# A change to a kernel

A Trainium2 kernel in Tile for eight cores. Each change is traced through the code before it is run; then its result is given, and at the end why.

## The inputs

From the reference program:

~~~python
kernel_name = 'mk_conv_seq_d2_conv_nchw512_80eca2'
~~~

The reference program's inputs, by name, type and shape, before any split over the cores:

~~~text
x: bfloat16 [8, 512, 32, 32]
L0_conv_Wq: bfloat16 [512, 512]
L0_conv_bq: bfloat16 [512]
L0_conv_Wk: bfloat16 [512, 512]
L0_conv_bk: bfloat16 [512]
L0_conv_Wv: bfloat16 [512, 512]
L0_conv_bv: bfloat16 [512]
L0_conv_Wo: bfloat16 [512, 512]
L0_conv_bo: bfloat16 [512]
L0_conv_gamma: bfloat16 [512]
L0_conv_beta: bfloat16 [512]
L1_conv_gamma: bfloat16 [512]
L1_conv_beta: bfloat16 [512]
L1_conv_w_qkv: bfloat16 [1536, 512]
L1_conv_b_qkv: bfloat16 [1536]
L1_conv_w_proj: bfloat16 [512, 512]
L1_conv_b_proj: bfloat16 [512]
~~~

## The kernel

This version passes the check below.

~~~python
import contextlib
import concourse.bass as bass
import concourse.tile as tile
from concourse import mybir
from concourse.libnrt import PhysicalAddress, get_dma_mask_from_physical, logical_to_physical_core_id
from concourse.masks import make_identity
BF = mybir.dt.bfloat16
F32 = mybir.dt.float32
ALU = mybir.AluOpType
ACTF = mybir.ActivationFunctionType
AX = mybir.AxisListType
ET = mybir.EngineType
EPS = 1e-5
def input_shard_spec():
    return {"x": (("core_a", "core_b", "hbm"), None, None, None)}
def kernel(tc, ins, outs):
    nc = tc.nc
    out = outs[0]
    V, S, G, T = nc.vector, nc.scalar, nc.gpsimd, nc.tensor
    groups = [list(range(8))]
    with tc.sbuf_pool(name="const", bufs=1) as cp, tc.sbuf_pool(name="work", bufs=2) as wp:
        with tc.sbuf_pool(name="l0", bufs=1) as lp:
            xs = lp.tile([128, 4, 1024], BF, name="xs")
            xv = ins["x"][0].rearrange("(k p) h w -> p k (h w)", p=128)
            for k in range(4):
                (nc.sync if k % 2 == 0 else nc.scalar).dma_start(out=xs[:, k, :], in_=xv[:, k, :])
            wnat = {}
            for i, n in enumerate(("Wv", "Wq", "Wk", "Wo")):
                w = lp.tile([128, 4, 512], BF, name="n" + n)
                (nc.sync if i % 2 == 0 else nc.scalar).dma_start(
                    out=w[:], in_=ins["L0_conv_" + n].rearrange("(k p) o -> p k o", p=128))
                wnat[n] = w
            ident = cp.tile([128, 128], BF, name="ident")
            make_identity(nc, ident[:])
            S.preload_act_table_set("natural_log_exp_and_others")
            epst = cp.tile([128, 1], F32, name="epst")
            V.memset(epst[:], EPS)
            wz = cp.tile([128, 512], BF, name="wz")
            V.memset(wz[:], 0.0)
            with tc.psum_pool(name="pw", bufs=1) as pw:
                pwt = pw.tile([128, 512], F32, name="pwt")
                for _ in range(4):
                    T.matmul(pwt[:], lhsT=wz[:, 0:128], rhs=wz[:], start=True, stop=True)
            xT = lp.tile([128, 8, 514], BF, name="xT")
            V.memset(xT[:, :, 0:2], 1.0)
            xh = cp.tile([128, 4, 3], BF, name="xh")
            V.memset(xh[:], 0.0)
            lrow = lp.tile([128, 512], BF, name="lrow")
            V.memset(lrow[:], 0.0)
            rrow = lp.tile([128, 512], BF, name="rrow")
            V.memset(rrow[:], 0.0)
            rsc = cp.tile([128, 1], F32, name="rsc")
            vecs = [("L0_conv_bk", 4), ("L0_conv_gamma", 4), ("L0_conv_beta", 4),
                    ("L1_conv_gamma", 4), ("L1_conv_beta", 4), ("L1_conv_b_proj", 4), ("L1_conv_b_qkv", 12)]
            bq2 = lp.tile([2, 512], BF, name="bq2")
            V.memset(bq2[:], 0.0)
            bv2 = lp.tile([2, 512], BF, name="bv2")
            G.dma_start(out=bq2[1:2, :], in_=ins["L0_conv_bq"][:].unsqueeze(0))
            G.dma_start(out=bv2[:], in_=ins["L0_conv_bv"][:].unsqueeze(0).to_broadcast([2, 512]))
            vrow = lp.tile([36, 128], BF, name="vrow")
            vo = {}
            off = 0
            for n, c in vecs:
                G.dma_start(out=vrow[off:off + c, :], in_=ins[n].rearrange("(k p) -> k p", p=128))
                vo[n] = off
                off += c
            wq1 = cp.tile([128, 12, 512], BF, name="wq1")
            wqv = ins["L1_conv_w_qkv"].rearrange("(k p) o -> p k o", p=128)
            for i in range(3):
                nc.sync.dma_start(out=wq1[:, 4 * i:4 * i + 4, :], in_=wqv[:, 4 * i:4 * i + 4, :])
            wp1 = cp.tile([128, 4, 512], BF, name="wp1")
            nc.scalar.dma_start(out=wp1[:], in_=ins["L1_conv_w_proj"].rearrange("(k p) o -> p k o", p=128))
            identp = lp.tile([128, 896], BF, name="identp")
            G.memset(identp[:], 0.0)
            G.tensor_copy(identp[:, 384:512], ident[:])
            bmask = lp.tile([128, 2, 64], BF, name="bmask")
            G.memset(bmask[:], 1.0)
            G.affine_select(out=bmask[:], in_=bmask[:], compare_op=ALU.is_ge, fill=0.0, base=0,
                            pattern=[[-64, 2], [0, 64]], channel_multiplier=1)
            G.affine_select(out=bmask[:], in_=bmask[:], compare_op=ALU.is_ge, fill=0.0, base=63,
                            pattern=[[64, 2], [0, 64]], channel_multiplier=-1)
            G.memset(rsc[:], 1024.0)
            G.affine_select(out=rsc[:], in_=rsc[:], compare_op=ALU.is_ge, fill=1.0, base=-1,
                            pattern=[[0, 1]], channel_multiplier=1)
            vaug = cp.tile([128, 8, 8, 65], BF, name="vaug")
            G.memset(vaug[:, :, :, 64:65], 1.0)
            gavg = cp.tile([128, 8, 16], F32, name="gavg")
            G.memset(gavg[:], 1.0 / 16.0)
            G.affine_select(out=gavg[:], in_=gavg[:], compare_op=ALU.is_ge, fill=0.0, base=0,
                            pattern=[[-16, 8], [0, 16]], channel_multiplier=1)
            G.affine_select(out=gavg[:], in_=gavg[:], compare_op=ALU.is_ge, fill=0.0, base=15,
                            pattern=[[16, 8], [0, 16]], channel_multiplier=-1)
            y = cp.tile([128, 4, 1024], BF, name="y")
            wT = cp.tile([128, 4, 1536], BF, name="wT")
            wpT = cp.tile([128, 4, 512], BF, name="wpT")
            vcol = cp.tile([128, 36], F32, name="vcol")
            vcolb = cp.tile([128, 36], BF, name="vcolb")
            every = [cp.tile([128, 8, 24], F32, name=f"every{g}") for g in range(2)]
            st = cp.tile([128, 4, 2, 6], F32, name="st")
            def col(n, i=0, c=4):
                o = vo[n] + i
                return vcol[:, o:o + c]
            def colb(n, i=0, c=1):
                o = vo[n] + i
                return vcolb[:, o:o + c]
            def rsqrt_eps(dst, var):
                S.activation(out=dst, in_=var, func=ACTF.Ln, bias=epst[:])
                S.activation(out=dst, in_=dst, func=ACTF.Exp, scale=-0.5)
            cnt = [0]
            def evac(dst, src, e=None):
                cnt[0] += 1
                if e is V or (e is None and cnt[0] % 2):
                    V.tensor_copy(dst, src)
                else:
                    S.copy(dst, src)
            with tc.psum_pool(name="ptr", bufs=3) as ptr:
                def transp(dst, src_fn, n=4, e=None):
                    pt = ptr.tile([128, 1024], BF, name="pt")
                    for i in range(n):
                        T.transpose(pt[:, i * 128:(i + 1) * 128], src_fn(i), ident[:])
                    evac(dst, pt[:, :n * 128], e)
                wvT = lp.tile([128, 4, 512], BF, name="wvT")
                wqT = lp.tile([128, 4, 512], BF, name="wqT")
                woT = lp.tile([128, 4, 512], BF, name="woT")
                gsb = lp.tile([128, 4, 512], BF, name="gsb")
                with tc.psum_pool(name="pg", bufs=1) as pg:
                    gps = [pg.tile([128, 129 + 128 * i if i < 3 else 512], F32, name=f"g{i}") for i in range(4)]
                    xh3 = pg.tile([128, 1], F32, name="xh3")
                    for i in range(4):
                        pt = ptr.tile([128, 1024], BF, name="pt")
                        for j in range(8):
                            T.transpose(pt[:, j * 128:(j + 1) * 128], xs[:, i, j * 128:(j + 1) * 128], ident[:])
                        for g in range(2):
                            evac(xT[:, 4 * g:4 * g + 4, 2 + i * 128:130 + i * 128],
                                 pt[:, 512 * g:512 * g + 512].rearrange("p (a b) -> p a b", a=4))
                        for j in range(8):
                            T.matmul(gps[i][:], lhsT=xT[:, j, 2 + i * 128:130 + i * 128],
                                     rhs=xT[:, j, (2 if i == 3 else 1):130 + 128 * i], start=j == 0, stop=j == 7)
                            if i == 3:
                                T.matmul(xh3[:], lhsT=xT[:, j, 2 + i * 128:130 + i * 128], rhs=xT[:, j, 1:2],
                                         start=j == 0, stop=j == 7)
                        o = 0 if i == 3 else 1
                        evac(gsb[:, i, 0:128 * (i + 1)], gps[i][:, o:o + 128 * (i + 1)])
                        V.tensor_copy(xh[:, i, 1:2], xh3[:] if i == 3 else gps[i][:, 0:1])
                    for i in range(4):
                        transp(wvT[:, i, :], lambda e: wnat["Wv"][:, e, i * 128:(i + 1) * 128])
                    for i in range(4):
                        transp(wqT[:, i, :], lambda e: wnat["Wq"][:, e, i * 128:(i + 1) * 128])
                    for j in range(3):
                        transp(gsb[:, j, (j + 1) * 128:512], lambda i: gsb[:, j + 1 + i, j * 128:(j + 1) * 128], n=3 - j)
                with tc.psum_pool(name="pm", bufs=4) as pm, tc.psum_pool(name="pm2", bufs=1) as pm2:
                    t1 = lp.tile([128, 4, 512], BF, name="t1")
                    for o in range(4):
                        ps = pm.tile([128, 512], F32, name="ps")
                        for k in range(4):
                            T.matmul(ps[:], lhsT=gsb[:, k, o * 128:(o + 1) * 128], rhs=wvT[:, k, :],
                                     start=k == 0, stop=k == 3)
                        evac(t1[:, o, :], ps[:])
                    pv = ptr.tile([128, 1024], BF, name="pt")
                    T.transpose(pv[:, 0:36], vrow[:], ident[0:36, 0:36])
                    V.tensor_copy(vcol[:], pv[:, 0:36])
                    V.tensor_copy(vcolb[:], pv[:, 0:36])
                    ps = pm.tile([128, 512], F32, name="ps")
                    for k in range(4):
                        T.matmul(ps[0:2, :], lhsT=xh[:, k, 1:3], rhs=wqT[:, k, :], start=k == 0, stop=k == 3)
                    V.tensor_tensor(out=lrow[0:2, :], in0=ps[0:2, :], in1=bq2[:], op=ALU.add)
                    ps = pm.tile([128, 512], F32, name="ps")
                    for k in range(4):
                        T.matmul(ps[0:2, :], lhsT=xh[:, k, 0:2], rhs=wvT[:, k, :], start=k == 0, stop=k == 3)
                    V.scalar_tensor_tensor(out=rrow[0:2, :], in0=bv2[:], scalar=rsc[0:2, :], in1=ps[0:2, :],
                                           op0=ALU.mult, op1=ALU.add)
                    for i in range(4):
                        transp(woT[:, i, :], lambda c: wnat["Wo"][:, c, i * 128:(i + 1) * 128])
                    bsb = lp.tile([128, 4, 512], BF, name="bsb")
                    c1 = cp.tile([128, 4], BF, name="c1")
                    mbd = lp.tile([128, 4, 128], BF, name="mbd")
                    pc = pm2.tile([128, 8], F32, name="pc")
                    for p in range(4):
                        q = slice(p * 128, (p + 1) * 128)
                        psm = pm.tile([128, 512], F32, name="ps")
                        for k in range(4):
                            T.matmul(psm[:, 0:128], lhsT=wqT[:, k, q], rhs=t1[:, k, q], start=k == 0, stop=False)
                        T.matmul(psm[:, 0:128], lhsT=lrow[:, q], rhs=rrow[:, q], start=False, stop=True)
                        V.tensor_tensor(out=mbd[:, p, :], in0=psm[:, 0:128], in1=bmask[:].rearrange("p a b -> p (a b)"), op=ALU.mult)
                    for p in range(4):
                        ps = pm.tile([128, 512], F32, name="ps")
                        T.matmul(ps[:], lhsT=mbd[:, p, :], rhs=wnat["Wk"][:, p, :], start=True, stop=True)
                        evac(bsb[:, p, :], ps[:])
                        T.matmul(pc[:, p:p + 1], lhsT=mbd[:, p, :], rhs=colb("L0_conv_bk", p), start=True, stop=True)
                    V.tensor_copy(c1[:], pc[:, 0:4])
                    at = lp.tile([128, 4, 512], BF, name="at")
                    for o in range(4):
                        ps = pm.tile([128, 512], F32, name="ps")
                        for p in range(4):
                            T.matmul(ps[:], lhsT=bsb[:, p, o * 128:(o + 1) * 128], rhs=woT[:, p, :],
                                     start=p == 0, stop=p == 3)
                        V.tensor_tensor(out=at[:, o, :], in0=ps[:], in1=identp[:, 384 - 128 * o:896 - 128 * o], op=ALU.add)
                    for c in range(4):
                        for p in range(4):
                            T.matmul(pc[:, 4 + c:5 + c], lhsT=woT[:, p, c * 128:(c + 1) * 128], rhs=c1[:, p:p + 1],
                                     start=p == 0, stop=p == 3)
                    cvec = cp.tile([128, 4], F32, name="cvec")
                    V.tensor_copy(cvec[:], pc[:, 4:8])
                    mv = cp.tile([128, 4, 2], F32, name="mv")
                    md = cp.tile([128, 4], F32, name="md")
                    gmv = cp.tile([128, 4, 2], F32, name="gmv")
                    sm = cp.tile([128, 8, 4], F32, name="sm")
                    rstd, a_, d_, t0, gv, grs, t_, dz = (sm[:, i, :] for i in range(8))
                    pr = cp.tile([128, 2, 4], F32, name="pr")
                    mz = cp.tile([128, 2, 4], F32, name="mz")
                    me = cp.tile([128, 2, 2, 2], F32, name="me")
                    gm = cp.tile([128, 4], F32, name="gm")
                    sd = cp.tile([128, 2, 4], F32, name="sd")
                    xn = cp.tile([128, 4, 1024], BF, name="xn")
                    def y_part(c, h):
                        ps = pm.tile([128, 512], F32, name="ps")
                        for k in range(4):
                            T.matmul(ps[:], lhsT=at[:, k, c * 128:(c + 1) * 128], rhs=xs[:, k, h * 512:(h + 1) * 512],
                                     start=k == 0, stop=k == 3)
                        V.bn_stats(out=st[:, c, h, :], in_=ps[:])
                        S.activation(out=y[:, c, h * 512:(h + 1) * 512], in_=ps[:], func=ACTF.Identity,
                                     bias=cvec[:, c:c + 1])
                        if h:
                            stm = st[:, c, :, :].rearrange("p a (b e) -> p (a b) e", b=2)[:, :, 1]
                            V.tensor_scalar(out=stm, in0=stm, scalar1=cvec[:, c:c + 1], scalar2=None, op0=ALU.add)
                    def exchange(xc, g):
                        inc = xc.remote_dma_broadcast_einops(
                            every[g][:], st[:, 2 * g:2 * g + 2, :, :].rearrange("p a b c -> p (a b c)"),
                            remote_sem=xc.sems[g], repeat="R p f -> S p R f")
                        xc.wait_inc(xc.sems[g], inc, acquire=[every[g][:]])
                    def local_stats(g):
                        for c in (2 * g, 2 * g + 1):
                            V.bn_aggr(out=mv[:, c, :], in_=st[:, c, :, :].rearrange("p a b -> p (a b)"))
                    def norm1(g):
                        q = slice(2 * g, 2 * g + 2)
                        ev = every[g][:].rearrange("p r (c f) -> p r c f", c=2)
                        for c in range(2):
                            V.bn_aggr(out=gmv[:, 2 * g + c, :], in_=ev[:, :, c, :])
                        rsqrt_eps(rstd[:, q], gmv[:, q, 1])
                        V.tensor_tensor(out=md[:, q], in0=mv[:, q, 0], in1=gmv[:, q, 0], op=ALU.subtract)
                    def norm2(g):
                        q = slice(2 * g, 2 * g + 2)
                        V.tensor_tensor(out=a_[:, q], in0=rstd[:, q], in1=col("L0_conv_gamma")[:, q], op=ALU.mult)
                        V.tensor_tensor(out=pr[:, 0, q], in0=md[:, q], in1=a_[:, q], op=ALU.mult)
                        V.tensor_tensor(out=pr[:, 1, q], in0=a_[:, q], in1=a_[:, q], op=ALU.mult)
                        V.tensor_tensor(out=t0[:, q], in0=gmv[:, q, 0], in1=a_[:, q], op=ALU.mult)
                        V.tensor_tensor(out=me[:, g, 0, :], in0=pr[:, 0, q], in1=col("L0_conv_beta")[:, q], op=ALU.add)
                        V.tensor_tensor(out=mz[:, 1, q], in0=pr[:, 1, q], in1=mv[:, q, 1], op=ALU.mult)
                        V.tensor_tensor(out=d_[:, q], in0=col("L0_conv_beta")[:, q], in1=t0[:, q], op=ALU.subtract)
                        V.tensor_tensor(out=mz[:, 0, q], in0=me[:, g, 0, :], in1=me[:, g, 0, :], op=ALU.mult)
                        V.tensor_tensor(out=sd[:, 0, q], in0=a_[:, q], in1=col("L1_conv_gamma")[:, q], op=ALU.mult)
                        V.tensor_tensor(out=me[:, g, 1, :], in0=mz[:, 0, q], in1=mz[:, 1, q], op=ALU.add)
                    def norm3(g, pgn):
                        q = slice(2 * g, 2 * g + 2)
                        T.matmul(pgn[:, 0:4], lhsT=gavg[:].rearrange("p a b -> p (a b)"),
                                 rhs=me[:, g, :, :].rearrange("p a b -> p (a b)"), start=True, stop=True)
                        V.tensor_copy(gm[:, q], pgn[:, 0:2])
                        V.tensor_tensor(out=t0[:, q], in0=gm[:, q], in1=gm[:, q], op=ALU.mult)
                        V.tensor_tensor(out=sd[:, 1, q], in0=d_[:, q], in1=gm[:, q], op=ALU.subtract)
                        V.tensor_tensor(out=gv[:, q], in0=pgn[:, 2:4], in1=t0[:, q], op=ALU.subtract)
                        V.tensor_tensor(out=sd[:, 1, q], in0=sd[:, 1, q], in1=col("L1_conv_gamma")[:, q], op=ALU.mult)
                        V.tensor_scalar(out=gv[:, q], in0=gv[:, q], scalar1=0.0, scalar2=None, op0=ALU.max)
                        rsqrt_eps(grs[:, q], gv[:, q])
                    def norm4(g):
                        q = slice(2 * g, 2 * g + 2)
                        V.tensor_tensor(out=sd[:, :, q], in0=sd[:, :, q], in1=grs[:, q].unsqueeze(1).to_broadcast([128, 2, 2]), op=ALU.mult)
                        V.tensor_tensor(out=t_[:, q], in0=sd[:, 1, q], in1=col("L1_conv_beta")[:, q], op=ALU.add)
                    def xn_part(e, k, h):
                        hs = slice(h * 512, (h + 1) * 512)
                        if e is S:
                            S.activation(out=xn[:, k, hs], in_=y[:, k, hs], func=ACTF.Identity, scale=sd[:, 0, k:k + 1],
                                         bias=t_[:, k:k + 1])
                        else:
                            e.tensor_scalar(out=xn[:, k, hs], in0=y[:, k, hs], scalar1=sd[:, 0, k:k + 1],
                                            scalar2=t_[:, k:k + 1], op0=ALU.mult, op1=ALU.add)
                    def wt_tr(i, g, e):
                        transp(wT[:, i, g * 512:(g + 1) * 512], lambda b: wq1[:, 4 * g + b, i * 128:(i + 1) * 128], e=e)
                    def dummy(n):
                        pw = pm.tile([128, 512], F32, name="ps")
                        for _ in range(n):
                            T.matmul(pw[:], lhsT=wz[:, 0:128], rhs=wz[:], start=True, stop=True)
                    pgn0 = pm2.tile([128, 8], F32, name="pc")
                    order = tc.manual_schedule(engines={ET.PE, ET.Activation, ET.DVE})
                    order.__enter__()
                    with tc.collective(replica_groups=groups, shared_outs=[every[0][:], every[1][:]], sems=2) as xc:
                        for c in range(2):
                            for h in range(2):
                                y_part(c, h)
                        exchange(xc, 0)
                        y_part(2, 0)
                        local_stats(0)
                        y_part(2, 1)
                        y_part(3, 0)
                        norm1(0)
                        y_part(3, 1)
                        exchange(xc, 1)
                    norm2(0)
                    for i, g in ((0, 1), (1, 1), (0, 0)):
                        wt_tr(i, g, S)
                    dummy(4)
                    norm3(0, pgn0)
                    local_stats(1)
                    wt_tr(1, 0, V)
                    dummy(1)
                    wt_tr(0, 2, S)
                    dummy(1)
                    wt_tr(1, 2, S)
                    dummy(4)
                    norm4(0)
                    norm1(1)
                    xn_part(V, 0, 0)
                    xn_part(V, 1, 0)
                    norm2(1)
        chunks = [(0, 512), (512, 256), (768, 256)]
        qsb = cp.tile([128, 4, 1024], BF, name="qsb")
        ksb = cp.tile([128, 4, 1024], BF, name="ksb")
        aT = cp.tile([128, 4, 1024], BF, name="aT")
        a_sb = cp.tile([128, 8, 512], BF, name="a_sb")
        o_sb = cp.tile([128, 8, 512], BF, name="o_sb")
        ov = out.rearrange("b (k p) h w -> p b k (h w)", p=128)
        with tc.psum_pool(name="psS", bufs=3, reuse_waits="tile") as psS, tc.psum_pool(name="psM", bufs=2, reuse_waits="tile") as psM, \
                tc.sbuf_pool(name="pp", bufs=2, reuse_waits="tile") as ppool, \
                tc.sbuf_pool(name="l1", bufs=1, reuse_waits="tile") as l1, contextlib.ExitStack() as es:
            rcv = l1.tile([128, 8, 7, 512], BF, name="rcv")
            cc = es.enter_context(tc.collective(replica_groups=groups, shared_outs=[rcv[:]], sems=8))
            def qk_mm(ps, w, p, h, ks):
                for k in ks:
                    T.matmul(ps, lhsT=wT[:, k, 512 * w + p * 128:512 * w + (p + 1) * 128],
                             rhs=xn[:, k, h * 512:(h + 1) * 512], start=k == 0, stop=k == 3)
            def qk_out(ps, w, p, h, e=V):
                o = vo["L1_conv_b_qkv"] + 4 * w + p
                if e is S:
                    S.activation(out=(qsb, ksb)[w][:, p, h * 512:(h + 1) * 512], in_=ps, func=ACTF.Identity, bias=vcol[:, o:o + 1])
                    return
                V.tensor_scalar(out=(qsb, ksb)[w][:, p, h * 512:(h + 1) * 512], in0=ps, scalar1=vcol[:, o:o + 1],
                                scalar2=None, op0=ALU.add)
            def qk_group(w, p, h):
                ps = psM.tile([128, 512], F32, name="ps")
                qk_mm(ps[:], w, p, h, range(4))
                qk_out(ps[:], w, p, h)
            def v_mm(ps, s, ks):
                for k in ks:
                    T.matmul(ps, lhsT=xn[:, k, s * 128:(s + 1) * 128], rhs=wT[:, k, 1024:1536], start=k == 0, stop=k == 3)
            def v_out(ps, s):
                V.tensor_copy(vaug[:, s, :, 0:64], ps.rearrange("p (a b) -> p a b", a=8))
            def v_group(s):
                ps = psM.tile([128, 512], F32, name="ps")
                v_mm(ps[:], s, range(4))
                v_out(ps[:], s)
            P = {}
            def s_batch(p, ch, b):
                t0_, n = chunks[ch]
                m = 512 // n
                if (p, ch) not in P:
                    P[p, ch] = ppool.tile([128, 8, 2, 512], BF, name="P")
                slots = []
                for i in range(2):
                    s0 = (2 * b + i) * m
                    ps = psS.tile([128, 2, 512], F32, name="s")
                    for j in range(m):
                        for r in range(2):
                            q = slice(64 * r, 64 * r + 64)
                            T.matmul(ps[:, r, j * n:(j + 1) * n], lhsT=ksb[q, p, (s0 + j) * 128:(s0 + j + 1) * 128],
                                     rhs=qsb[q, p, t0_:t0_ + n], start=True, stop=True)
                    slots.append((s0, ps))
                for s0, ps in slots:
                    S.activation(out=P[p, ch][:, s0:s0 + m, :, 0:n].rearrange("p s r n -> p r s n"),
                                 in_=ps[:].rearrange("p r (s n) -> p r s n", n=n), func=ACTF.Exp, scale=0.125)
            av = {}
            def av_count(ch):
                return 2 * chunks[ch][1] // 128
            def av_group(p, ch, g):
                t0_, n = chunks[ch]
                m = n // 128
                r, tt = g // m, g % m
                first, last = (tt == 0, tt == m - 1) if m == 4 else (g == 0, g == 2 * m - 1)
                if first:
                    av[0] = psM.tile([128, 512], F32, name="ps")
                i = tt if m == 4 else g
                ap = av[0]
                for s in range(8):
                    T.matmul(ap[:, i * 65:(i + 1) * 65], lhsT=P[p, ch][:, s, r, tt * 128:(tt + 1) * 128],
                             rhs=vaug[:, s, 2 * p + r, :], start=s == 0, stop=s == 7)
                if last:
                    j = i + 1
                    a = ap[:, 0:j * 65].rearrange("p (t c) -> p t c", c=65)
                    rc = wp.tile([128, 4, 1], F32, name="rc")
                    V.reciprocal(rc[:, 0:j, :], a[:, :, 64:65])
                    tt0 = t0_ // 128
                    if m == 4:
                        V.tensor_tensor(out=a_sb[:, tt0:tt0 + m, (2 * p + r) * 64:(2 * p + r + 1) * 64],
                                        in0=a[:, :, 0:64], in1=rc[:, 0:j, :].to_broadcast([128, j, 64]), op=ALU.mult)
                    else:
                        V.tensor_tensor(out=a_sb[:, tt0:tt0 + m, p * 128:(p + 1) * 128].rearrange("p t (r c) -> p r t c", r=2),
                                        in0=a[:, :, 0:64].rearrange("p (r t) c -> p r t c", r=2),
                                        in1=rc[:, 0:j, :].to_broadcast([128, j, 64]).rearrange("p (r t) c -> p r t c", r=2),
                                        op=ALU.mult)
            def at_group(ch, *ks):
                t0_, n = chunks[ch]
                pt = psM.tile([128, 1024], BF, name="ps")
                for j, k in enumerate(ks):
                    for t in range(n // 128):
                        o = j * n + t * 128
                        T.transpose(pt[:, o:o + 128], a_sb[:, t0_ // 128 + t, k * 128:(k + 1) * 128], ident[:])
                V.tensor_copy(aT[:, ks[0]:ks[-1] + 1, t0_:t0_ + n], pt[:, 0:len(ks) * n].rearrange("p (k t) -> p k t", t=n))
            def piece(ch, i):
                return (i, [i]) if ch == 0 else (2 + 2 * ch + i, [2 * i, 2 * i + 1])
            def proj_group(ch, i):
                t0_, n = chunks[ch]
                pi, cs = piece(ch, i)
                ps = psM.tile([128, 512], F32, name="ps")
                for j, c in enumerate(cs):
                    for k in range(4):
                        T.matmul(ps[:, j * n:(j + 1) * n], lhsT=wpT[:, k, c * 128:(c + 1) * 128], rhs=aT[:, k, t0_:t0_ + n],
                                 start=k == 0, stop=k == 3)
                V.tensor_tensor(out=o_sb[:, pi, :].rearrange("p (c t) -> p c t", t=n), in0=ps[:].rearrange("p (c t) -> p c t", t=n),
                                in1=zr[:, cs[0]:cs[-1] + 1, t0_:t0_ + n], op=ALU.add)
                send((ch, i))
            def send(*items):
                for arm in tc.SwitchCoreId([ET.Pool, ET.SP], n=128):
                    me = arm.logical % 8
                    base = arm.logical - me
                    dst = logical_to_physical_core_id(base, arm.node_id_4)
                    if me:
                        pa = PhysicalAddress.from_phys(dst)
                        mask = get_dma_mask_from_physical(arm.pa.phys, dst)
                        for ch, i in items:
                            pi, cs = piece(ch, i)
                            cc.remote_dma(rcv[:, pi, me - 1, :], o_sb[:, pi, :], remote_sem=cc.sems[pi], pid=pa.pnc,
                                          routing_id=pa.rid, dma_engine_mask=mask)
                    else:
                        inc = sum(bin(get_dma_mask_from_physical(
                            logical_to_physical_core_id(base + r, arm.node_id_4), dst)).count("1") for r in range(1, 8))
                        for ch, i in items:
                            t0_, n = chunks[ch]
                            pi, cs = piece(ch, i)
                            for j, c in enumerate(cs):
                                nc.sync.dma_start(out=ov[:, 0, c, t0_:t0_ + n], in_=o_sb[:, pi, j * n:(j + 1) * n])
                        for ch, i in items:
                            t0_, n = chunks[ch]
                            pi, cs = piece(ch, i)
                            if pi == 0:
                                cc.wait_entry_barrier(synchronizes=[rcv[:]])
                            cc.wait_inc(cc.sems[pi], inc, acquire=[rcv[:, pi, :, :]])
                            for j, c in enumerate(cs):
                                nc.sync.dma_start(out=ov[:, 1:8, c, t0_:t0_ + n], in_=rcv[:, pi, :, j * n:(j + 1) * n])
            def q(p, h):
                return lambda: qk_group(0, p, h)
            def kk(p, h):
                return lambda: qk_group(1, p, h)
            def q(p, h):
                return lambda: qk_group(0, p, h)
            def kk(p, h):
                return lambda: qk_group(1, p, h)
            def vv(s):
                return lambda: v_group(s)
            def aa(ch, *ks):
                return lambda: at_group(ch, *ks)
            def pp(ch, i):
                return lambda: proj_group(ch, i)
            def w_tr(w1, wt, i, g, e):
                pt = psM.tile([128, 1024], BF, name="ps")
                for b in range(4):
                    T.transpose(pt[:, b * 128:(b + 1) * 128], w1[:, 4 * g + b, i * 128:(i + 1) * 128], ident[:])
                evac(wt[:, i, g * 512:(g + 1) * 512], pt[:, 0:512], e)
            pa = psS.tile([128, 2, 512], F32, name="s")
            pd = psS.tile([128, 2, 512], F32, name="s")
            early = [(pa[:, 0, :], 0), (pa[:, 1, :], 1)]
            qk_mm(pd[:, 0, :], 1, 0, 0, (0, 1))
            qk_mm(pd[:, 1, :], 0, 0, 0, (0, 1))
            pgn1 = psM.tile([128, 512], F32, name="ps")
            norm3(1, pgn1)
            xn_part(V, 0, 1)
            xn_part(V, 1, 1)
            v_mm(early[0][0], 0, (0, 1))
            w_tr(wq1, wT, 2, 1, S)
            w_tr(wq1, wT, 3, 1, S)
            v_mm(early[1][0], 1, (0, 1))
            w_tr(wq1, wT, 2, 0, S)
            w_tr(wq1, wT, 3, 0, S)
            norm4(1)
            for k in (2, 3):
                xn_part(V, k, 0)
            qk_mm(pd[:, 0, :], 1, 0, 0, (2, 3))
            qk_out(pd[:, 0, :], 1, 0, 0)
            qk_mm(pd[:, 1, :], 0, 0, 0, (2, 3))
            qk_out(pd[:, 1, :], 0, 0, 0, S)
            w_tr(wq1, wT, 2, 2, S)
            w_tr(wq1, wT, 3, 2, S)
            xn_part(V, 2, 1)
            xn_part(S, 3, 1)
            for ps, s in early:
                v_mm(ps, s, (2, 3))
                v_out(ps, s)
            order.__exit__(None, None, None)
            zr = cp.tile([128, 4, 1024], F32, name="zr")
            def wpt(i):
                return lambda: w_tr(wp1, wpT, i, 0, V)
            def residual():
                pcp = psM.tile([128, 512], F32, name="ps")
                for c in range(4):
                    for k in range(4):
                        T.matmul(pcp[:, c:c + 1], lhsT=wpT[:, k, c * 128:(c + 1) * 128], rhs=colb("L1_conv_b_qkv", 8 + k),
                                 start=k == 0, stop=k == 3)
                V.tensor_tensor(out=dz, in0=pcp[:, 0:4], in1=d_, op=ALU.add)
                V.tensor_tensor(out=dz, in0=dz, in1=col("L1_conv_b_proj"), op=ALU.add)
                for k in range(4):
                    G.tensor_scalar(out=zr[:, k, :], in0=y[:, k, :], scalar1=a_[:, k:k + 1], scalar2=dz[:, k:k + 1],
                                    op0=ALU.mult, op1=ALU.add)
            units = [(p, ch) for ch in range(3) for p in range(4)]
            pre = {(0, 0): [kk(0, 1), vv(2)], (0, 1): [vv(3), vv(4)], (0, 2): [q(1, 0), kk(1, 0)],
                   (0, 3): [vv(5), vv(6), vv(7)],
                   (1, 0): [kk(1, 1)], (1, 1): [kk(2, 0)], (1, 2): [q(2, 0)], (1, 3): [wpt(0)],
                   (2, 0): [kk(2, 1)], (2, 1): [kk(3, 0)], (2, 2): [q(3, 0)], (2, 3): [wpt(2)],
                   (3, 0): [kk(3, 1)], (3, 1): [q(0, 1)], (3, 2): [q(1, 1)], (3, 3): [residual],
                   (4, 0): [aa(0, 0)], (4, 1): [q(2, 1)],
                   (5, 0): [aa(0, 3)], (5, 1): [pp(0, 1)],
                   (6, 0): [q(3, 1)], (6, 1): [pp(0, 2)],
                   (7, 0): [pp(0, 3)],
                   (8, 1): [aa(1, 0, 1, 2)],
                   (9, 0): [aa(1, 3)], (9, 1): [pp(1, 1)],
                   (10, 1): [aa(2, 0)],
                   (11, 0): [aa(2, 1)]}
            post = {(1, 3): [wpt(1)], (2, 3): [wpt(3)],
                    (4, 0): [aa(0, 1)], (4, 1): [aa(0, 2)],
                    (5, 0): [pp(0, 0)],
                    (9, 0): [pp(1, 0)]}
            order = tc.manual_schedule(engines={ET.PE})
            order.__enter__()
            for u, (p, ch) in enumerate(units):
                nb = chunks[ch][1] // 128
                for b in range(nb):
                    s_batch(p, ch, b)
                    for f in pre.get((u, b), []):
                        f()
                    if u:
                        pu = units[u - 1]
                        ng = av_count(pu[1])
                        for g in range(ng * b // nb, ng * (b + 1) // nb):
                            av_group(*pu, g)
                    for f in post.get((u, b), []):
                        f()
            t0_, n = chunks[2]
            at_group(2, 2)
            acc = []
            for i in range(2):
                ps = psS.tile([128, 2, 512], F32, name="s")
                acc.append(ps)
                for j in range(2):
                    c = 2 * i + j
                    for k in range(3):
                        T.matmul(ps[:, j, 0:n], lhsT=wpT[:, k, c * 128:(c + 1) * 128], rhs=aT[:, k, t0_:t0_ + n],
                                 start=k == 0, stop=False)
            for g in range(4):
                av_group(*units[11], g)
            at_group(2, 3)
            for i in range(2):
                for j in range(2):
                    c = 2 * i + j
                    T.matmul(acc[i][:, j, 0:n], lhsT=wpT[:, 3, c * 128:(c + 1) * 128], rhs=aT[:, 3, t0_:t0_ + n],
                             start=False, stop=True)
                V.tensor_tensor(out=o_sb[:, 6 + i, :].rearrange("p (c t) -> p c t", t=n), in0=acc[i][:, :, 0:n],
                                in1=zr[:, 2 * i:2 * i + 2, t0_:t0_ + n], op=ALU.add)
            order.__exit__(None, None, None)
            send((2, 0), (2, 1))
~~~

## The check

Each version is built for the chip and then run in the instruction-level simulator with its race detector on. The run must end, and the outputs must be finite and agree with the reference within bounds. A version can fail by a data race, a semaphore race, a deadlock, NaN or inf, wrong values, a read of memory that it has not written, or a refusal by the build. The simulator fills memory that was never written with NaN and refuses most reads of bytes that still belong to an earlier tile. Tile gives a tile its slot at its first write; tiles of one tag take their slots in the order in which the code first writes them, while other ready work may be reordered; a deadlock over slots is found when the kernel is built.

## Change 1, to the kernel above

~~~diff
--- before.py
+++ after.py
@@ -322,7 +322,7 @@
                 tc.sbuf_pool(name="pp", bufs=2, reuse_waits="tile") as ppool, \
                 tc.sbuf_pool(name="l1", bufs=1, reuse_waits="tile") as l1, contextlib.ExitStack() as es:
             rcv = l1.tile([128, 8, 7, 512], BF, name="rcv")
-            cc = es.enter_context(tc.collective(replica_groups=groups, shared_outs=[rcv[:]], sems=8))
+            cc = es.enter_context(tc.collective(replica_groups=groups, shared_outs=[rcv[:]], sems=10))
             def qk_mm(ps, w, p, h, ks):
                 for k in ks:
                     T.matmul(ps, lhsT=wT[:, k, 512 * w + p * 128:512 * w + (p + 1) * 128],
@@ -348,24 +348,24 @@
                 v_mm(ps[:], s, range(4))
                 v_out(ps[:], s)
             P = {}
-            def s_batch(p, ch, b):
-                t0_, n = chunks[ch]
-                m = 512 // n
-                if (p, ch) not in P:
-                    P[p, ch] = ppool.tile([128, 8, 2, 512], BF, name="P")
+            def s_batch(items):
                 slots = []
-                for i in range(2):
-                    s0 = (2 * b + i) * m
+                for p, ch, b in items:
+                    t0_, n = chunks[ch]
+                    m = 512 // n
+                    if (p, ch) not in P:
+                        P[p, ch] = ppool.tile([128, 8, 2, 512], BF, name="P")
+                    s0 = b * m
                     ps = psS.tile([128, 2, 512], F32, name="s")
                     for j in range(m):
                         for r in range(2):
                             q = slice(64 * r, 64 * r + 64)
                             T.matmul(ps[:, r, j * n:(j + 1) * n], lhsT=ksb[q, p, (s0 + j) * 128:(s0 + j + 1) * 128],
                                      rhs=qsb[q, p, t0_:t0_ + n], start=True, stop=True)
-                    slots.append((s0, ps))
-                for s0, ps in slots:
-                    S.activation(out=P[p, ch][:, s0:s0 + m, :, 0:n].rearrange("p s r n -> p r s n"),
-                                 in_=ps[:].rearrange("p r (s n) -> p r s n", n=n), func=ACTF.Exp, scale=0.125)
+                    slots.append((P[p, ch][:, s0:s0 + m, :, 0:n].rearrange("p s r n -> p r s n"),
+                                  ps[:].rearrange("p r (s n) -> p r s n", n=n)))
+                for dst, src in slots:
+                    S.activation(out=dst, in_=src, func=ACTF.Exp, scale=0.125)
             av = {}
             def av_count(ch):
                 return 2 * chunks[ch][1] // 128
@@ -404,19 +404,24 @@
                         T.transpose(pt[:, o:o + 128], a_sb[:, t0_ // 128 + t, k * 128:(k + 1) * 128], ident[:])
                 V.tensor_copy(aT[:, ks[0]:ks[-1] + 1, t0_:t0_ + n], pt[:, 0:len(ks) * n].rearrange("p (k t) -> p k t", t=n))
             def piece(ch, i):
-                return (i, [i]) if ch == 0 else (2 + 2 * ch + i, [2 * i, 2 * i + 1])
+                if ch == 0:
+                    return i, [i], (i, slice(0, 512))
+                if ch == 1:
+                    return 4 + i, [2 * i, 2 * i + 1], (4 + i, slice(0, 512))
+                return 6 + i, [i], (6 + i // 2, slice((i % 2) * 256, (i % 2 + 1) * 256))
             def proj_group(ch, i):
                 t0_, n = chunks[ch]
-                pi, cs = piece(ch, i)
+                _, cs, (o, _) = piece(ch, i)
                 ps = psM.tile([128, 512], F32, name="ps")
                 for j, c in enumerate(cs):
                     for k in range(4):
                         T.matmul(ps[:, j * n:(j + 1) * n], lhsT=wpT[:, k, c * 128:(c + 1) * 128], rhs=aT[:, k, t0_:t0_ + n],
                                  start=k == 0, stop=k == 3)
-                V.tensor_tensor(out=o_sb[:, pi, :].rearrange("p (c t) -> p c t", t=n), in0=ps[:].rearrange("p (c t) -> p c t", t=n),
+                V.tensor_tensor(out=o_sb[:, o, :].rearrange("p (c t) -> p c t", t=n), in0=ps[:].rearrange("p (c t) -> p c t", t=n),
                                 in1=zr[:, cs[0]:cs[-1] + 1, t0_:t0_ + n], op=ALU.add)
                 send((ch, i))
             def send(*items):
+                items = [(chunks[ch], piece(ch, i)) for ch, i in items]
                 for arm in tc.SwitchCoreId([ET.Pool, ET.SP], n=128):
                     me = arm.logical % 8
                     base = arm.logical - me
@@ -424,26 +429,22 @@
                     if me:
                         pa = PhysicalAddress.from_phys(dst)
                         mask = get_dma_mask_from_physical(arm.pa.phys, dst)
-                        for ch, i in items:
-                            pi, cs = piece(ch, i)
-                            cc.remote_dma(rcv[:, pi, me - 1, :], o_sb[:, pi, :], remote_sem=cc.sems[pi], pid=pa.pnc,
+                        for _, (sem, cs, (o, w)) in items:
+                            cc.remote_dma(rcv[:, o, me - 1, w], o_sb[:, o, w], remote_sem=cc.sems[sem], pid=pa.pnc,
                                           routing_id=pa.rid, dma_engine_mask=mask)
                     else:
                         inc = sum(bin(get_dma_mask_from_physical(
                             logical_to_physical_core_id(base + r, arm.node_id_4), dst)).count("1") for r in range(1, 8))
-                        for ch, i in items:
-                            t0_, n = chunks[ch]
-                            pi, cs = piece(ch, i)
+                        for (t0_, n), (sem, cs, (o, w)) in items:
                             for j, c in enumerate(cs):
-                                nc.sync.dma_start(out=ov[:, 0, c, t0_:t0_ + n], in_=o_sb[:, pi, j * n:(j + 1) * n])
-                        for ch, i in items:
-                            t0_, n = chunks[ch]
-                            pi, cs = piece(ch, i)
-                            if pi == 0:
+                                nc.sync.dma_start(out=ov[:, 0, c, t0_:t0_ + n], in_=o_sb[:, o, w.start + j * n:w.start + (j + 1) * n])
+                        for (t0_, n), (sem, cs, (o, w)) in items:
+                            if sem == 0:
                                 cc.wait_entry_barrier(synchronizes=[rcv[:]])
-                            cc.wait_inc(cc.sems[pi], inc, acquire=[rcv[:, pi, :, :]])
+                            cc.wait_inc(cc.sems[sem], inc, acquire=[rcv[:, o, :, w]])
                             for j, c in enumerate(cs):
-                                nc.sync.dma_start(out=ov[:, 1:8, c, t0_:t0_ + n], in_=rcv[:, pi, :, j * n:(j + 1) * n])
+                                nc.sync.dma_start(out=ov[:, 1:8, c, t0_:t0_ + n],
+                                                  in_=rcv[:, o, :, w.start + j * n:w.start + (j + 1) * n])
             def q(p, h):
                 return lambda: qk_group(0, p, h)
             def kk(p, h):
@@ -508,58 +509,52 @@
                     G.tensor_scalar(out=zr[:, k, :], in0=y[:, k, :], scalar1=a_[:, k:k + 1], scalar2=dz[:, k:k + 1],
                                     op0=ALU.mult, op1=ALU.add)
             units = [(p, ch) for ch in range(3) for p in range(4)]
-            pre = {(0, 0): [kk(0, 1), vv(2)], (0, 1): [vv(3), vv(4)], (0, 2): [q(1, 0), kk(1, 0)],
-                   (0, 3): [vv(5), vv(6), vv(7)],
-                   (1, 0): [kk(1, 1)], (1, 1): [kk(2, 0)], (1, 2): [q(2, 0)], (1, 3): [wpt(0)],
-                   (2, 0): [kk(2, 1)], (2, 1): [kk(3, 0)], (2, 2): [q(3, 0)], (2, 3): [wpt(2)],
-                   (3, 0): [kk(3, 1)], (3, 1): [q(0, 1)], (3, 2): [q(1, 1)], (3, 3): [residual],
-                   (4, 0): [aa(0, 0)], (4, 1): [q(2, 1)],
-                   (5, 0): [aa(0, 3)], (5, 1): [pp(0, 1)],
-                   (6, 0): [q(3, 1)], (6, 1): [pp(0, 2)],
-                   (7, 0): [pp(0, 3)],
-                   (8, 1): [aa(1, 0, 1, 2)],
-                   (9, 0): [aa(1, 3)], (9, 1): [pp(1, 1)],
-                   (10, 1): [aa(2, 0)],
-                   (11, 0): [aa(2, 1)]}
-            post = {(1, 3): [wpt(1)], (2, 3): [wpt(3)],
-                    (4, 0): [aa(0, 1)], (4, 1): [aa(0, 2)],
-                    (5, 0): [pp(0, 0)],
-                    (9, 0): [pp(1, 0)]}
+            slots, avs = [], {}
+            for u, (p, ch) in enumerate(units):
+                nb = chunks[ch][1] // 64
+                for b in range(nb):
+                    if u:
+                        ng = av_count(units[u - 1][1])
+                        avs[len(slots)] = [(*units[u - 1], g) for g in range(ng * b // nb, ng * (b + 1) // nb)]
+                    slots.append((p, ch, b))
+            fill = {0: [kk(0, 1), vv(2)], 1: [vv(3), vv(4)], 4: [q(1, 0), kk(1, 0), vv(5), vv(6), vv(7)],
+                    7: [kk(1, 1)], 10: [kk(2, 0)], 13: [q(2, 0), wpt(0)],
+                    16: [kk(2, 1), q(3, 0)], 19: [kk(3, 0), wpt(1)], 22: [wpt(2), wpt(3), aa(0, 0)],
+                    25: [kk(3, 1)], 28: [q(0, 1), residual, aa(0, 1)],
+                    31: [q(1, 1)], 34: [q(2, 1), aa(0, 2)],
+                    37: [aa(0, 3), pp(0, 0)], 40: [q(3, 1), pp(0, 1)], 43: [pp(0, 2)], 46: [pp(0, 3), aa(1, 0)],
+                    49: [aa(1, 1, 2)], 52: [aa(1, 3), pp(1, 0)], 55: [pp(1, 1)], 58: [aa(2, 0)], 61: [aa(2, 1)]}
             order = tc.manual_schedule(engines={ET.PE})
             order.__enter__()
-            for u, (p, ch) in enumerate(units):
-                nb = chunks[ch][1] // 128
-                for b in range(nb):
-                    s_batch(p, ch, b)
-                    for f in pre.get((u, b), []):
-                        f()
-                    if u:
-                        pu = units[u - 1]
-                        ng = av_count(pu[1])
-                        for g in range(ng * b // nb, ng * (b + 1) // nb):
-                            av_group(*pu, g)
-                    for f in post.get((u, b), []):
-                        f()
+            i0 = 0
+            while i0 < len(slots):
+                i1 = i0 + 1 if i0 == 0 else min(i0 + 3, len(slots))
+                s_batch(slots[i0:i1])
+                fl = [f for i in range(i0, i1) for f in fill.get(i, [])]
+                gl = [g for i in range(i0, i1) for g in avs.get(i, [])]
+                while fl or gl:
+                    if fl:
+                        fl.pop(0)()
+                    for _ in range(2):
+                        if gl:
+                            av_group(*gl.pop(0))
+                i0 = i1
             t0_, n = chunks[2]
+            acc = [psS.tile([128, 2, 512], F32, name="s") for _ in range(2)]
+            def last_proj(ks):
+                for c in range(4):
+                    for k in ks:
+                        T.matmul(acc[c // 2][:, c % 2, 0:n], lhsT=wpT[:, k, c * 128:(c + 1) * 128], rhs=aT[:, k, t0_:t0_ + n],
+                                 start=k == 0, stop=k == 3)
+            last_proj((0, 1))
             at_group(2, 2)
-            acc = []
-            for i in range(2):
-                ps = psS.tile([128, 2, 512], F32, name="s")
-                acc.append(ps)
-                for j in range(2):
-                    c = 2 * i + j
-                    for k in range(3):
-                        T.matmul(ps[:, j, 0:n], lhsT=wpT[:, k, c * 128:(c + 1) * 128], rhs=aT[:, k, t0_:t0_ + n],
-                                 start=k == 0, stop=False)
             for g in range(4):
                 av_group(*units[11], g)
+            last_proj((2,))
             at_group(2, 3)
-            for i in range(2):
-                for j in range(2):
-                    c = 2 * i + j
-                    T.matmul(acc[i][:, j, 0:n], lhsT=wpT[:, 3, c * 128:(c + 1) * 128], rhs=aT[:, 3, t0_:t0_ + n],
-                             start=False, stop=True)
-                V.tensor_tensor(out=o_sb[:, 6 + i, :].rearrange("p (c t) -> p c t", t=n), in0=acc[i][:, :, 0:n],
-                                in1=zr[:, 2 * i:2 * i + 2, t0_:t0_ + n], op=ALU.add)
+            last_proj((3,))
+            for c in range(4):
+                V.tensor_tensor(out=o_sb[:, 6 + c // 2, (c % 2) * n:(c % 2 + 1) * n], in0=acc[c // 2][:, c % 2, 0:n],
+                                in1=zr[:, c, t0_:t0_ + n], op=ALU.add)
             order.__exit__(None, None, None)
-            send((2, 0), (2, 1))
+            send(*((2, c) for c in range(4)))
~~~

### Trace

1. The hunks in order.
 - `sems=8` becomes `sems=10` on the second collective.
 - `s_batch` takes a list of `(p, ch, b)`, one `psS` tile "s" each; tag "P" tiles are allocated inside it.
 - `piece` returns semaphore, channel blocks, and (o_sb/rcv slot, column window).
 - `proj_group` and `send` index by those.
 - `pre`/`post` give way to `slots`, `avs`, `fill`, in batches of 1 and then 3.
 - The tail uses `last_proj`, four separate adds and a send of four items.

2. Slot numbers. `nb = chunks[ch][1] // 64` gives 8 for chunk 0 and 4 for chunks 1 and 2. Units 0-3 occupy slots 0-31, units 4-7 slots 32-47, units 8-11 slots 48-63. Batches start at 0, 1, 4, 7, ..., 61, and 61 covers 61-63. Every `fill` key (0, 1, 4, 7, 10, ..., 61) is inside a batch, so no fill is dropped. With `s0 = b * m`, chunk 0 gives s0 0..7 and chunks 1 and 2 give 0, 2, 4, 6 with m=2, so all eight P rows are written.

3. Are qsb and ksb written before the score matmuls read them? Fills run after their own batch's scores, so each must sit in an earlier batch.
 - Slot 4 needs `kk(0,1)`: batch 0.
 - Slot 8, in batch 7, needs `q(1,0)`, `kk(1,0)`: batch 4. Slot 12, batch 10, needs `kk(1,1)`: batch 7.
 - Slot 16 needs `kk(2,0)` (10) and `q(2,0)` (13). Slot 20, batch 19, needs `kk(2,1)`: 16.
 - Slot 24, batch 22, needs `q(3,0)` (16) and `kk(3,0)` (19). Slot 28 needs `kk(3,1)`: 25.
 - Slot 32, batch 31, needs `q(0,1)`: 28. Slot 36, batch 34, needs `q(1,1)`: 31. Slot 40 needs `q(2,1)`: 34. Slot 44, batch 43, needs `q(3,1)`: 40.
 All are met.

4. Values side. The first `av_group` comes in batch 7 (slots 8 and 9). `vv(2)` to `vv(7)` are issued in batches 0, 1 and 4, and 0 and 1 come from `early`. P of unit 0 is complete with slot 7, whose Exp is issued in the same batch before the av groups. For a straddling batch, 31: `gl` holds unit 2 g7, then unit 3 g0..g3; unit 3's last P row is slot 31, issued in that `s_batch`. Complete.

5. Can the two P buffers lock? Batch 22 holds slots 22, 23, 24; slot 24 first writes P of unit 3, which needs the buffer of unit 1. Unit 1's av groups g6 and g7 belong to slots 22 and 23 and are issued after this `s_batch`. So the Exp of slot 24 waits for later tensor work. Does that tensor work wait for the Exp? PE order is: scores 22-24, fills, u1 g6, g7, u2 g0. The scores need only the three psS slots of batch 19, whose Exps are free. g6 and g7 read P of unit 1, written long before; u2 g0 reads P of unit 2, finished at Exp 23, ahead of Exp 24. The fills evacuate on V (`w_tr(..., V)`, `V.tensor_copy`), not on the blocked engine. Batch 25's scores need the psS slot of 24, but come after g7 on PE. There is no cycle.

6. The other straddles: slot 32 in batch 31 (waits u2 g7), 36 in 34 (waits unit 3's groups of slots 34, 35), 44 in 43, 48 in 46, 56 in 55, 60 in 58. In each, the last readers of the old P are in the same batch's `gl`, in front of the next batch's scores. Units starting at 16, 40 and 52 are aligned and already free. The shape of step 5 repeats.

7. psM has two slots. An open av tile holds one, for example unit 1 g4..g7 across slots 20-23; fills between take the other, one after another, each freed by a V evacuation that waits on no av group of the open tile. At a unit change `last` closes the old av tile before `first` opens another, since `gl` keeps slot order. One slot always circulates. Groups inside one av tile complete (`s` 0..7) before the next start flag; the PSUM page of the Trainium skill says the start flag clears bits, not data, so finished columns stay.

8. Transposes and projections. `aa(0,0)` at 22: unit 0 av ends at slot 15. `aa(0,1)` at 28: ends at 23. `aa(0,2)` at 34: slot 31, done in batch 31. `aa(0,3)` at 37: slot 35, done in batch 34. `pp(0,0)` follows it in the same list. `residual` at 28 has `wpt` 0..3 from 13, 19, 22, 22 and precedes the first zr read. `aa(1,0)` at 46 needs slot 39; `aa(1,1,2)` at 49 needs 47, which batch 46 covers; `aa(1,3)` at 52 needs 51. `aa(2,0)` at 58 needs 55; `aa(2,1)` at 61 needs 59. Each is earlier.

9. Tail. `last_proj((0, 1))` reads aT blocks 0 and 1 of chunk 2, ready from 58 and 61. `acc[c // 2][:, c % 2, 0:n]` puts the four sums at columns 0:256 of four different 2 KiB banks. Do four open accumulation groups destroy one another? The start flag's zero region is one bank, per the Trainium skill's PSUM page, and each bank carries one group; k=0 starts, k=3 stops, k=2 follows `at_group(2, 2)` and k=3 follows `at_group(2, 3)`. Unit 10's av, slots 60-63, is complete before `at_group(2, 2)`. The two acc tiles take two of three psS slots, released by the last Exps. The vector adds read [128, 256] fp32 PSUM with zr in SBUF: one PSUM input, legal.

10. Send. Semaphores are 0-3, 4-5 and 6-9: ten, matching `sems=10`, each used once, so no wait is shared between pieces. Chunk 2, c=3: o=7, window 256:512; the add writes `o_sb[:, 7, 256:512]`, the remote write lands in `rcv[:, 7, me-1, 256:512]`, the wait acquires that window and the store reads `w.start + 0` to 512 to channel block 3. `inc` sums mask bits over seven senders, and each sends once per semaphore under that same mask; the window halves row bytes, not the 128 partitions. The entry barrier is keyed to `sem == 0`, and `pp(0,0)` is the first send.

11. Weighing. The riskiest new access is the Exp that first writes P of a new unit before the last reads of its buffer are issued. It closes because `av_group(*gl.pop(0))` runs on PE in that same batch without needing that Exp. Fill order, banks and semaphores agree by count. The forecast is a pass; the remaining doubt is in how the builder handles slot waits.

Verdict before the run: it passes the check (chance of passing: 86 in 100).

### Result

The version passed the check.

## Why change 1 passed

A near version read memory that it had not written, or went out of bounds:

~~~text
concourse.bass_interp.WorkerFailure: Worker process crashed during simulation: 1 (exit code 1), 2 (exit code 1), 3 (exit code 1), 4 (exit code 1), 5 (exit code 1), 6 (exit code 1), 7 (exit code 1), 8 (exit code 1)
Worker 1 raised RuntimeError: Attempt to read data for sbuf tensor qsb_700 (id: 56) accessed memory that's uninitialized
(The other workers' errors are in this exception's `raised`, and on stderr.)
~~~

From that version to this one:

~~~diff
--- before.py
+++ after.py
@@ -520,6 +520,6 @@
             fill = {0: [kk(0, 1), vv(2)], 1: [vv(3), vv(4)], 4: [q(1, 0), kk(1, 0), vv(5), vv(6), vv(7)],
                     7: [kk(1, 1)], 10: [kk(2, 0)], 13: [q(2, 0), wpt(0)],
-                    16: [kk(2, 1), wpt(1)], 19: [kk(3, 0), wpt(2)], 22: [q(3, 0), wpt(3)],
-                    25: [kk(3, 1), aa(0, 0)], 28: [q(0, 1), residual, aa(0, 1)],
+                    16: [kk(2, 1), q(3, 0)], 19: [kk(3, 0), wpt(1)], 22: [wpt(2), wpt(3), aa(0, 0)],
+                    25: [kk(3, 1)], 28: [q(0, 1), residual, aa(0, 1)],
                     31: [q(1, 1)], 34: [q(2, 1), aa(0, 2)],
                     37: [aa(0, 3), pp(0, 0)], 40: [q(3, 1), pp(0, 1)], 43: [pp(0, 2)], 46: [pp(0, 3), aa(1, 0)],
~~~

The easiest place to break was the order of fills against scores. Each batch issues `s_batch(slots[i0:i1])` first and its fills afterwards, so a fill that feeds a score must sit in an earlier batch. Unit 3 on chunk 0 starts at slot 24 (three units of eight slots), and slot 24 belongs to the batch 22, 23, 24. Its matmul reads `qsb[q, p, t0_:t0_ + n]` with p = 3, columns 0:512, and those bytes are written only by `q(3, 0)`.

The passing line is `16: [kk(2, 1), q(3, 0)], 19: [kk(3, 0), wpt(1)]`: both writers are issued before batch 22. In the near version `q(3, 0)` stood at key 22, in the batch whose scores already read it, so the read was traced before any write and no dependency could hold it back. The message names an uninitialized read of `qsb_700`, which fits; it does not name the instruction, but of the lines that differ only the place of `q(3, 0)` changes when a part of qsb is written. The other moved fills write wpT and aT, and stay ahead of their readers.

The rule comes from the code and the message: Tile orders a read after writes already traced, and the simulator refuses a matmul's read of unwritten bytes.

On a chip. No chip run of this version is shown, and a pass in the simulator leaves that open.

The trace in hindsight. The forecast was right. Step 3 decided it: "Slot 24, batch 22, needs `q(3,0)` (16) and `kk(3,0)` (19)" names the margin: the near version lacked its first half, `q(3, 0)` ahead of batch 22, while `kk(3, 0)` stood at 19 in both versions. One false statement is in step 5: "PE order is: scores 22-24, fills, u1 g6, g7, u2 g0." The loop pops one fill and then up to two av groups, so after the scores the order is `wpt(2)`, u1 g6, g7, `wpt(3)`, u2 g0, `aa(0, 0)`; none of these waits for the Exp of slot 24, so the conclusion of the step holds. Step 6 is right that the units starting at 16, 40 and 52 are aligned and free, since the last groups that read their old buffers are issued in batches 13, 37 and 49. Its list of the other straddles leaves out slot 8, in batch 7, 8, 9; slot 8 takes the second, unused P buffer, so nothing hangs on it. The result settles the open doubt about slot waits for this build and simulator.

To carry over. When a schedule is regrouped so that a batch issues several units' scores before its fills, find the batch that holds each unit's first slot and check that every producer of its operands is listed in an earlier batch.
